# A change to a kernel

A Trainium2 kernel in Tile. Each change is traced through the code before it is run; then its result is given, and at the end why.

## The reference

~~~python
import numpy as np
import jax
import jax.numpy as jnp
def _softmax(x, axis=-1):
    return jax.nn.softmax(x, axis=axis)
def _gelu(x):
    return jax.nn.gelu(x, approximate=True)
def _silu(x):
    return jax.nn.silu(x)
def _sigmoid(x):
    return jax.nn.sigmoid(x)
def _layernorm(x, axis=-1, eps=1e-05):
    m = jnp.mean(x, axis=axis, keepdims=True)
    v = jnp.var(x, axis=axis, keepdims=True)
    return (x - m) / jnp.sqrt(v + eps)
def _scatter_add(tgt, idx, src, axis=0):
    return tgt.at[idx].add(src)
def _segment_sum(src, seg, n):
    return jax.ops.segment_sum(src, seg, n)
kernel_name = 'mk_gnn_resnorm_d1_gnn_r8_b42399'
def setup_inputs(seed: int=0):
    np.random.seed(seed)
    _w = jnp.asarray
    def _rec_inputs():
        import jax
        import jax.numpy as jnp
        _gk = jax.random.key(seed)
        x = -0.000202 + 1 * jax.random.normal(jax.random.fold_in(_gk, 1), (12500, 128), jnp.float32)
        _s = jax.random.randint(jax.random.fold_in(_gk, 2), (200000,), 0, 12500, jnp.int32)
        _d = jax.random.randint(jax.random.fold_in(_gk, 3), (200000,), 0, 12500, jnp.int32)
        _loop = jnp.arange(12500, dtype=jnp.int32)
        src = jnp.concatenate([_s, _d, _loop])
        dst = jnp.concatenate([_d, _s, _loop])
        _o = jnp.argsort(dst, stable=True)
        src = src[_o]
        dst = dst[_o]
        return (x, src, dst)
    x, src, dst = _rec_inputs()
    def _L0_gnn_setup():
        import jax, jax.numpy as jnp
        import numpy as np
        N_NODES = 6250
        N_EDGES = 100000
        IN_FEAT = 128
        OUT_FEAT = 128
        key = jax.random.key(seed)
        ks = jax.random.split(key, 9)
        s = 1.0 / np.sqrt(IN_FEAT)
        return {'x': jax.random.normal(ks[0], (N_NODES, IN_FEAT), dtype=jnp.float32), 'src': jax.random.randint(ks[1], (N_EDGES,), 0, N_NODES), 'dst': jax.random.randint(ks[2], (N_EDGES,), 0, N_NODES), 'W1': jax.random.uniform(ks[3], (IN_FEAT, OUT_FEAT), jnp.float32, -s, s), 'b1': jax.random.uniform(ks[4], (OUT_FEAT,), jnp.float32, -s, s), 'W2': jax.random.uniform(ks[5], (OUT_FEAT, 1), jnp.float32, -s, s), 'b2': jax.random.uniform(ks[6], (1,), jnp.float32, -s, s), 'W4': jax.random.uniform(ks[7], (IN_FEAT, OUT_FEAT), jnp.float32, -s, s), 'b4': jax.random.uniform(ks[8], (OUT_FEAT,), jnp.float32, -s, s)}
    _L0_gnn_all = _L0_gnn_setup()
    _L0_gnn_in = {k: v for k, v in _L0_gnn_all.items() if k in ('W1', 'b1', 'W2', 'b2', 'W4', 'b4')}
    del _L0_gnn_all
    return {'x': x, 'src': src, 'dst': dst, 'L0_gnn_W1': _L0_gnn_in['W1'], 'L0_gnn_b1': _L0_gnn_in['b1'], 'L0_gnn_W2': _L0_gnn_in['W2'], 'L0_gnn_b2': _L0_gnn_in['b2'], 'L0_gnn_W4': _L0_gnn_in['W4'], 'L0_gnn_b4': _L0_gnn_in['b4']}
def reference(x, src, dst, L0_gnn_W1, L0_gnn_b1, L0_gnn_W2, L0_gnn_b2, L0_gnn_W4, L0_gnn_b4):
    import jax
    import jax.numpy as jnp
    def _L0_gnn_ref(x, src, dst, W1, b1, W2, b2, W4, b4):
        import jax, jax.numpy as jnp
        import numpy as np
        N_NODES = 6250
        N_EDGES = 100000
        IN_FEAT = 128
        OUT_FEAT = 128
        n_nodes = x.shape[0]
        theta = x[dst] - x[src]
        w = jax.nn.sigmoid(jax.nn.relu(theta @ W1 + b1) @ W2 + b2)
        w_theta = w * theta
        agg = jax.ops.segment_sum(w_theta, dst, num_segments=n_nodes)
        indeg = jax.ops.segment_sum(jnp.ones((dst.shape[0], 1), x.dtype), dst, num_segments=n_nodes)
        return agg + indeg * (x @ W4 + b4)
    x = _layernorm(x + _L0_gnn_ref(x, src, dst, L0_gnn_W1, L0_gnn_b1, L0_gnn_W2, L0_gnn_b2, L0_gnn_W4, L0_gnn_b4), axis=-1)
    return x
_drawn_inputs = setup_inputs
def setup_inputs(seed=0):
    import zlib
    import numpy as np
    out = dict(_drawn_inputs(seed))
    spreads = {}
    factors = {'L0_gnn_b1': 26.638}
    for name, (base, spread) in spreads.items():
        noise = np.random.default_rng([zlib.crc32(name.encode()), seed]).standard_normal(out[name].shape)
        drawn = base * np.exp(spread * noise) if base else spread * noise
        out[name] = jnp.asarray(drawn.astype(out[name].dtype))
    for name, factor in factors.items():
        out[name] = (out[name] * factor).astype(out[name].dtype)
    return out
~~~

## The kernel

This version passes the check below. Parts that the changes do not touch are left out, as marked.

~~~python
from contextlib import ExitStack, contextmanager
import concourse.bass as bass
import concourse.tile as tile
from concourse import mybir
from concourse.bass import IndirectOffsetOnAxis, ds
from concourse.masks import make_identity
from concourse._compat import with_exitstack
F32 = mybir.dt.float32
BF16 = mybir.dt.bfloat16
F16 = mybir.dt.float16
I32 = mybir.dt.int32
U16 = mybir.dt.uint16
AF = mybir.ActivationFunctionType
OP = mybir.AluOpType
AX = mybir.AxisListType
SP = mybir.EngineType.SP
IN_ORDER = {mybir.EngineType.PE, mybir.EngineType.DVE, mybir.EngineType.Activation}
P = 128
D = 128
K = 8
J = K // 2
# ... lines 22 to 28 stand in the diff
TG = 7
NZ = 7
NW = 4
AHEAD = 4
LB = 6
NH = 8
NX = NH // 2
FIRST = P // K
# ... lines 37 to 60 stand in the diff
NOT = P
EPS = 1e-5
# ... lines 63 to 76 left out
):
    nc = tc.nc
    N = x.shape[0]
    E = src.shape[0]
    E1 = PLAIN * BE
    NS = PLAIN - (E1 - E) // CE
    NF = PLAIN + (E - E1) // CE
# ... lines 84 to 90 stand in the diff
    n0 = len(chunks) * P * TC
    while n0 < N:
        t = max(1, (N - n0) // P)
        p_ = min(P, (N - n0) // t)
        chunks.append((n0, p_, t))
        n0 += p_ * t
    const = ctx.enter_context(tc.tile_pool(name="const", bufs=1))
# ... lines 98 to 104 stand in the diff
    placed = {0: (const.tile([P, K, PLAIN], I32, name="src0"),
                  const.tile([P, K, PLAIN], BF16, name="rel0"),
                  const.tile([P, K, PLAIN], BF16, name="off0"))}
    def set_of(s):
        s0 = 0 if s < PLAIN else PLAIN + (s - PLAIN) // P * P
# ... lines 110 to 115 left out
    def load(i):
        s0, n, full = sets[i]
        es = ep.tile([P, WE], I32, name="es")
        ed = ep.tile([P, CE + 1], I32, name="ed")
# ... lines 120 to 131 left out
        with nc.allow_non_contiguous_dma(reason="each block's first dst"):
            nc.sync.dma_start(bb[:n], bass.AP(
                tensor=dst.tensor, offset=dst.offset + e0, ap=[[SUB * CE, n // SUB], [0, SUB], [1, 1]]))
# ... lines 135 to 141 stand in the diff
        assert used_of[0] <= HT * HB * HS
# ... lines 143 to 148 stand in the diff
            nc.sync.dma_start(base_r[:, c0:c1], bass.AP(
                tensor=dst.tensor, offset=dst.offset + e0, ap=[[0, 1], [step, c1 - c0]]))
    load_bases(0, FIRST)
    wts = const.tile([P, 2, D], F32, name="wts")
    nc.sync.dma_start(wts[:, 0, :], W1)
# ... lines 154 to 167 stand in the diff
    src_g = load_first(src, FIRST, MORE)
    dst_g = load_first(dst, FIRST, MORE)
    ident_b = const.tile([P, P], BF16, name="ident_b")
# ... lines 171 to 173 left out
    iota_p = const.tile([P, 1], F32, name="iota_p")
    nc.gpsimd.iota(iota_p, pattern=[[0, 1]], base=0, channel_multiplier=1,
                   allow_small_or_imprecise_dtypes=True)
# ... lines 177 to 184 stand in the diff
    nc.vector.memset(ones_r, 1.0)
    cps = ctx.enter_context(tc.tile_pool(name="ps_c", bufs=1, space=bass.MemoryType.PSUM))
    fix = cps.tile([P, 512], F32, name="fix")
    iota_f = fix[:, :WB].rearrange("p (o m) -> p o m", o=1)
    own_f = fix[:, WB:WB + D]
# ... lines 190 to 241 stand in the diff
        nc.vector.tensor_scalar(nodes, iota_row[:, :HT], node_c, -1.0, op0=OP.add, op1=OP.mult)
        most = const.tile([P, 1], F32, name="most")
# ... lines 244 to 263 stand in the diff
    def pairs(s):
        return J if s < NF else JT
# ... lines 266 to 278 left out
    def gather(s):
        (src_i, _, _), i = set_of(s)
        for k in slots(s):
# ... lines 282 to 286 left out
            if s < NH and 0 <= at < len(table_steps):
                waits.append((table_steps[at], mybir.DependencyClass.Sync))
            for other, kind in waits:
                tc.add_manual_dep(
                    ins.ins, other.ins.name,
                    mybir.DependencyInfo(kind, mybir.DependencyReason.DATA), reason="gathers' pace")
# ... lines 293 to 302 stand in the diff
    NB = 12 + HR
    bad = const.tile([P, 12 + NB * len(sets)], F32, name="bad")
    nc.vector.memset(bad, 0.0)
    def bases(c0, c1, ps):
# ... lines 307 to 314 stand in the diff
        first = first_c[:, c0:c1]
        nc.vector.tensor_copy(first, pb)
        for h in range(SUB):
# ... lines 318 to 326 stand in the diff
        nc.vector.tensor_copy(bad[:, 0:1], base_c[:, 0:1, 0])
        nc.vector.tensor_scalar(bad[:, 1:2], base_c[:, NK - 1:, 0], -1.0, float(N - WB),
                                op0=OP.mult, op1=OP.add)
# ... lines 330 to 349 left out
        pt = ps.tile([P, 2 * P * G], F32, name="px")[:, :n]
# ... lines 351 to 355 left out
        pt = first_turned(t, ps)
# ... lines 357 to 360 left out
        nc.vector.tensor_tensor(o, pt, spread_k(first_c), op=OP.subtract)
        r = turn_r.rearrange("p (k s) -> p k s", k=K)[:, :, :m]
        nc.vector.tensor_tensor(r, pt, spread_k(base_cs), op=OP.subtract)
# ... lines 364 to 367 left out
    def place(i, scratch, es, ed, bb):
        s0, n, full = sets[i]
        es, ed, bb = es[:n], ed[:n], bb[:n]
        apart, most = hot_c
# ... lines 372 to 386 left out
        t = ep.tile([P, WE], F32, name="et")[:n]
# ... lines 388 to 391 left out
        C = -(-CE // 3)
# ... lines 393 to 406 left out
        v.tensor_sub(b[:, 4:5], b[:, 4:5], c[:, 3:4])
        v.memset(b[:, 5:7], 0.0)
# ... lines 409 to 419 stand in the diff
            left[:, :whole].rearrange("p (a m) -> p a m", m=PM),
            t[:, :whole].rearrange("p (a m) -> p a m", m=PM),
            apart[:n].rearrange("p (o m) -> p o m", o=1).to_broadcast([n, WE // PM, PM]), op=OP.add)
# ... lines 423 to 425 left out
        for r in range(HR):
# ... lines 427 to 442 left out
            hs = hs.rearrange("p (a m) -> p a m", m=HS)
            ti = hs[:, 3, :]
            v.tensor_scalar(ti, top, -float(r * HOT), None, op0=OP.add)
# ... lines 446 to 471 stand in the diff
            m = at.stop - at.start
            pw = scratch()[:n, :P * G]
            odd, count, far_on = pw[:, :m + 1], pw[:, C + 1:C + 1 + m], pw[:, 2 * C + 1:2 * C + 1 + m]
            q = ep.tile([P, P * G], F32, name="eq")[:n]
            keep, out_, mark = (q[:, i * C:i * C + m] for i in range(3))
# ... lines 477 to 491 left out
            v.tensor_scalar(out_, keep, -1.0, 1.0, op0=OP.mult, op1=OP.add)
            v.tensor_tensor_scan(count, out_, most[:n].to_broadcast([n, m]),
                                 c[:, 4:5] if j else 0.0, op0=OP.add, op1=OP.min)
# ... lines 495 to 503 stand in the diff
        v.tensor_scalar(b[:full, 1:2], c[:full, 4:5], -1.0, float(WE - BE), op0=OP.mult, op1=OP.add)
        v.tensor_add(c[:, 14:15], c[:, 14:15], c[:, 4:5])
# ... lines 506 to 526 stand in the diff
        to = ep.tile([P, WE], I32, name="ed")[:n, :BE]
        v.tensor_scalar(to, w[:, :BE], BIG.bit_length() - 1, 2 * NOT - 1,
                        op0=OP.logical_shift_right, op1=OP.bitwise_and)
        to = to.rearrange("p (e h) -> p e h", h=2)
# ... lines 531 to 534 left out
        t = ep.tile([P, WE], F32, name="et")[:n]
        nc.scalar.activation(t[:, :BP], to[:, :, 0], AF.Identity, bias=c[:, 2:3])
# ... lines 537 to 547 stand in the diff
                at = slice(k % J * P, (k % J + 1) * P)
                nc.tensor.transpose(pt[:, k, :], e[:, k // J, at], ident[:n, :n])
# ... lines 550 to 555 left out
    with tc.manual_schedule(engines={SP}), tc.tile_pool(name="work", bufs=2) as wp, tc.tile_pool(
        name="ps_y", bufs=3, space=bass.MemoryType.PSUM
    ) as ps_y, tc.tile_pool(
        name="ps_l", bufs=1, space=bass.MemoryType.PSUM
    ) as ps_l:
        parts, blocks = {}, {}
        carry = [None]
        batch = []
        ready = []
# ... lines 565 to 568 left out
        def wide():
            return ps_l.tile([P, 2 * P * G], F32, name="px")
        def table_load(c):
            n0, np_, m = chunks[c]
# ... lines 573 to 577 left out
        def table_chunk(c, xt):
# ... lines 579 to 585 stand in the diff
                g = at.stop - g0
# ... lines 587 to 589 left out
                xT = next_xT()
                nc.scalar.activation(xT[:, :g, :np_], px[:, at, :np_], AF.Copy)
                py = ps_y.tile([P, G, D], F32, name="y")[:np_, :g]
                pu = ps_l.tile([P, G, D], F32, name="pd")[:np_, :g]
# ... lines 594 to 620 stand in the diff
            with ExitStack() as stack:
# ... lines 622 to 624 left out
        def load_block(b):
            base = nc.values_load(base_b[0:1, b:b + 1], engines=[SP], min_val=0, max_val=N - WB,
                                  skip_runtime_bounds_check_because="base_b is at most N - WB")
# ... lines 628 to 648 stand in the diff
            nc.sync.dma_start(u[:WB], u_d[ds(blocks[b]["base"], WB), :])
# ... lines 650 to 683 stand in the diff
                    pd = ps_l.tile([P, G, P], F32, name="pd")
                    pd = pd.rearrange("p k e -> p (k e)").bitcast(BF16)[:, :G * P]
# ... lines 686 to 707 stand in the diff
                d["y"].append(y)
                if s < NH:
                    px = wide().rearrange("p (k e) -> p k e", e=P)
                    for j in range(J):
                        nc.tensor.transpose(px[:, j, :], rows_of(s)[:, k0 + j, :], ident)
                    xT = next_xT()
# ... lines 714 to 720 stand in the diff
            (_, rel, _), i = set_of(s)
# ... lines 722 to 729 left out
        def logits(s):
            zs = rows_of(s)
            lg = parts[s]["lg"] = wp.tile([P, K, 1], F32, name="lg")
# ... lines 733 to 785 left out
        fetches = []
# ... lines 787 to 790 left out
        fetches = [(*f, i) for i, f in enumerate(fetches)]
# ... lines 792 to 815 left out
            pd = ps_l.tile([P, G, P], F32, name="pd").rearrange("p g e -> p (g e)")[:, :w]
# ... lines 817 to 834 left out
        def hot_rows(b):
            s = b * SUB
# ... lines 837 to 855 stand in the diff
                    accum_out=lg[:, q, :])
            wx = d["wxh"] = wxh_buf[b % len(wxh_buf)]
            nc.scalar.activation(wx[:, :, D:D + 1], lg, AF.Sigmoid, bias=b2_c)
        def hot_weights(b):
# ... lines 860 to 872 stand in the diff
                                    None, op0=OP.is_equal)
        def products(to, terms, first, last):
# ... lines 875 to 880 left out
        def add_up(s):
# ... lines 882 to 886 left out
            terms = [(d["ow"][k // J][:, k % J, :], wx[:, k, :]) for k in range(K)]
# ... lines 888 to 890 left out
        def add_block(b):
            sums_of(b)
            d = blocks[b]
            terms = []
            for s in range(b * SUB, b * SUB + SUB):
# ... lines 896 to 902 stand in the diff
            d = blocks[b]
# ... lines 904 to 920 left out
        def normalize(b):
            d = blocks.pop(b)
# ... lines 923 to 946 stand in the diff
                o = wp.tile([P, D], F32, name="o", bufs=3)
                nc.vector.tensor_scalar(o[:WB], vb, mean, rstd, op0=OP.subtract, op1=OP.mult)
# ... lines 949 to 958 left out
        first = place_first_src(0, FIRST, ps_l, src_f)
# ... lines 960 to 969 left out
        with after(done[0]):
# ... lines 971 to 977 stand in the diff
        steps = [place(0, lambda: where[0](), *load(0)), "k"]
        def advance(kinds, n=1):
            for _ in range(n):
                if steps[0] is None or steps[1] not in kinds:
                    return
                steps[1] = next(steps[0], None)
                if steps[1] is None:
                    steps[0] = None
# ... lines 986 to 994 left out
            place_first_dst(FIRST, MORE, ps_l, dst_g)
# ... lines 996 to 1002 stand in the diff
            for s in (0, 1):
                one_hot(s)
                if s == 0:
                    spread_y(0)
        def early_part(s):
            b, h = divmod(s, SUB)
# ... lines 1009 to 1017 stand in the diff
                if b + 1 < W0:
# ... lines 1019 to 1037 left out
            if h and b:
                normalize(b - 1)
# ... lines 1040 to 1047 stand in the diff
            early_part(s)
        load_u(PLAIN // SUB - 1)
# ... lines 1050 to 1057 left out
        def part(s):
# ... lines 1059 to 1096 left out
            if h == 0:
                if PLAIN // SUB <= b - 1 < NK:
# ... lines 1099 to 1114 stand in the diff
            for s in range(PLAIN, NS + 4):
                part(s)
    bad_i = const.tile([P, 1], I32, name="bad_i")
    with tc.tile_pool(name="post_ps", bufs=1, space=bass.MemoryType.PSUM) as pps:
# ... lines 1119 to 1127 left out
def any_dst(tc, x, out, src, dst, wneg, wts, b1, W2, b2_c, b4, b4_r, ident, iota_row, iota_p, eps_c):
    nc = tc.nc
    N = x.shape[0]
    E = src.shape[0]
    NT = -(-N // P)
    NF = N // P
    NR = (NT + 1) * P
# ... lines 1135 to 1137 left out
    with tc.tile_pool(name="g_dram", bufs=1, space=bass.MemoryType.DRAM) as dram:
        z = dram.tile([NR, 2 * D], F32, name="z")
        acc = dram.tile([NR, AW], F32, name="acc")
        with tc.tile_pool(name="g_pre", bufs=1) as ep:
            ZW = 3 * AW
# ... lines 1143 to 1151 left out
        with tc.tile_pool(name="g_tab", bufs=2) as tp, tc.tile_pool(
# ... lines 1153 to 1171 left out
        with tc.tile_pool(name="gen1", bufs=1) as g1, tc.tile_pool(
            name="gen", bufs=2
        ) as gp, tc.tile_pool(name="gen_ps", bufs=2, space=bass.MemoryType.PSUM) as gps:
# ... lines 1175 to 1178 left out
            b1_r = g1.tile([P, D], F32, name="b1_r")
            w2_r = g1.tile([P, D], F32, name="w2_r")
# ... lines 1181 to 1242 left out
        with tc.tile_pool(name="g_fin", bufs=2) as fp, tc.tile_pool(
# ... lines 1244 to 1295 left out
~~~

## The check

Each version is built for the chip and then run in the instruction-level simulator with its race detector on. The run must end, and the outputs must be finite and agree with the reference within bounds. A version can fail by a data race, a semaphore race, a deadlock, NaN or inf, wrong values, a read of memory that it has not written, or a refusal by the build. The simulator fills memory that was never written with NaN and refuses most reads of bytes that still belong to an earlier tile. Tile gives a tile its slot at its first write; tiles of one tag take their slots in the order in which the code first writes them, while other ready work may be reordered; a deadlock over slots is found when the kernel is built.

## Change 1, to the kernel above

~~~diff
--- before.py
+++ after.py
@@ -22,7 +22,8 @@
 BE = K * P
 SUB = 2
 WB = 96
-SW = 41
+SW = 48
+HALF = 64
 AW = 130
 G = 4
 TC = 8
@@ -37,24 +38,23 @@
 MORE = 6
 PLAIN = FIRST + MORE
 HS = 32
-HR = 6
+HR = 8
 HT = 5
 HB = 16
-HX = HB + 2
+HX = HB
 HK = HR * HS
-HQ = 3
-HP = 64
-HW = HP + HK + HP
+HQ = HK // P
 HOT = P * HT
-LEADS = (0, 2, 6, 8, 10, 14)
+LEADS = (0, 2, 4, 6, 8, 10, 12, 14)
 NU = 4
 BP = J * P
-RW = BP + HW
-NO = 3
-S3 = 3 * SW
-W0 = 5
-LAST = 112
-CE = 1228
+RW = BP + HK
+NO = 2
+NY = 4
+W0 = 4
+TOP = 256
+FLAG = 15
+CE = 1293
 WE = CE + 1
 PM = 31
 BIG = 1 << 16
@@ -84,7 +84,7 @@
     TAIL = E - E1 - (NF - PLAIN) * CE
     NK = NS // SUB
     JT = -(-TAIL // (2 * P))
-    assert HQ * P == SUB * HK and HX % SUB == 0 and PLAIN % SUB == 0
+    assert HK % P == 0 and HX % SUB == 0 and PLAIN % SUB == 0 and SW < HALF and SUB * HALF == P
     assert NS == NF + 1 and NS % SUB == 0 and TAIL <= BE and SUB == 2 and N < BIG
     assert CE - TAIL >= 2 * HR * HS
     chunks = [(n0, P, TC) for n0 in range(0, N - P * TC + 1, P * TC)]
@@ -98,7 +98,6 @@
     dram = ctx.enter_context(tc.tile_pool(name="dram", bufs=1, space=bass.MemoryType.DRAM))
     z = dram.tile([N, 2 * D], F32, name="z")
     u_d = dram.tile([N, D], F32, name="u_d")
-    y3d = dram.tile([3 * N, D], BF16, name="y3d")
     ep = ctx.enter_context(tc.tile_pool(name="edges", bufs=1))
     pp = ctx.enter_context(tc.tile_pool(name="placed", bufs=2))
     sets = [(s0, min(P, NS - s0), min(P, NF - s0)) for s0 in range(PLAIN, NS, P)]
@@ -135,7 +134,7 @@
         return es, ed, bb
     src_f = load_first(src, 0, FIRST)
     of_buf = const.tile([P, HT * HB * HS], F32, name="of")
-    used_of = [2 * SUB * P]
+    used_of = [0]
     def early(n, dtype=F32):
         a = used_of[0]
         used_of[0] = a + -(-n // (2 if dtype == BF16 else 1))
@@ -143,6 +142,9 @@
         t = of_buf[:, a:used_of[0]]
         return t if dtype == F32 else t.bitcast(dtype)
     base_r = early(NS, I32)[0:1, :]
+    x2_buf = [early(D) for _ in range(W0)]
+    for t in x2_buf:
+        nc.vector.memset(t, 0.0)
     def load_bases(c0, c1):
         e0, step = (c0 * BE, BE) if c0 < PLAIN else (E1, CE)
         with nc.allow_non_contiguous_dma(reason="each part's first dst"):
@@ -154,14 +156,16 @@
     dst_f = load_first(dst, 0, FIRST)
     load_bases(FIRST, PLAIN)
     load_bases(PLAIN, NS)
-    ident = const.tile([P, P], F32, name="ident")
+    wni = const.tile([P, 2, D], F32, name="wni")
+    wneg = wni[:, 0, :]
+    ident = wni[:, 1, :]
     make_identity(nc, ident)
     rows = {}
-    for name, v in (("b1_r", b1), ("w2_r", W2), ("b4_r", b4)):
+    for name, v in (("w2_r", W2), ("b4_r", b4)):
         rows[name] = const.tile([P, D], F32, name=name)
         nc.sync.dma_start(
             rows[name], bass.AP(tensor=v.tensor, offset=v.offset, ap=[[0, P], [1, D]]))
-    b4_r, b1_r, w2_r = rows["b4_r"], rows["b1_r"], rows["w2_r"]
+    b4_r, w2_r = rows["b4_r"], rows["w2_r"]
     b2_c = const.tile([P, 1], F32, name="b2_c")
     nc.sync.dma_start(b2_c, bass.AP(tensor=b2.tensor, offset=b2.offset, ap=[[0, P], [1, 1]]))
     nc.sync.dma_start(wts[:, 1, :], W4)
@@ -177,8 +181,6 @@
     lag = const.tile([P, P], F32, name="lag")
     nc.gpsimd.iota(lag, pattern=[[-1, P]], base=0, channel_multiplier=1,
                    allow_small_or_imprecise_dtypes=True)
-    wni = const.tile([P, 2, D], F32, name="wni")
-    wneg = wni[:, 0, :]
     eps_c = const.tile([P, 1], F32, name="eps_c")
     nc.vector.memset(eps_c, EPS)
     ones_r = const.tile([1, P], F32, name="ones_r")
@@ -190,52 +192,27 @@
     w2_b = fix[:, WB + D:WB + 2 * D]
     gate = fix[:, 512 - 2 * K:].rearrange("p (i k) -> p i k", k=K)
     w2_f = w2_r.rearrange("p (o m) -> p o m", o=1)
-    YB = WB + 3
-    oh_all = const.tile([P, NO * RW], BF16, name="oh")
-    assert 2 * BE <= NO * RW
-    y3_buf = [const.tile([P, SUB, D], BF16, name=f"y3{i}") for i in range(4)]
+    oh_all = const.tile([P, NO * RW], F32, name="oh")
+    assert BE <= NO * RW
+    y2_buf = [const.tile([P, D], F32, name=f"y2{i}") for i in range(NY)]
+    for t in y2_buf:
+        nc.vector.memset(t, 0.0)
+        for h in range(SUB):
+            nc.sync.dma_start(t[h * HALF + SW:h * HALF + SW + 1, :], b1.rearrange("(o d) -> o d", o=1))
     away = const.tile([P, 1], F32, name="away")
+    mine = const.tile([P, 1], F32, name="mine")
     def constants():
         nc.vector.tensor_copy(ident_b, ident)
         nc.vector.tensor_scalar_mul(wneg, wts[:, 0, :], -1.0)
-        nc.vector.tensor_copy(wni[:, 1, :], ident)
         nc.scalar.activation(fix[:, :WB], iota_row[:, :WB], AF.Copy)
         nc.scalar.activation(w2_b, w2_r, AF.Copy)
-        nc.vector.memset(oh_all, 1.0)
-        place_c = const.tile([P, 1], F32, name="place_c")
-        third = const.tile([P, 1], I32, name="third")
-        nc.vector.tensor_scalar(third, iota_p, 21846.0, None, op0=OP.mult)
-        nc.vector.tensor_scalar(third, third, 16, None, op0=OP.logical_shift_right)
-        nc.vector.tensor_copy(place_c, third)
-        nc.vector.tensor_scalar(away, place_c, -1.0, None, op0=OP.mult)
-        term = const.tile([P, 1], F32, name="term")
-        nc.vector.scalar_tensor_tensor(term, place_c, -3.0, iota_p, op0=OP.mult, op1=OP.add)
-        used = const.tile([P, 1], F32, name="used")
-        nc.vector.tensor_scalar(used, iota_p, float(S3), -1.0, op0=OP.is_lt, op1=OP.mult)
-        m12 = const.tile([P, 1], F32, name="m12")
-        nc.vector.scalar_tensor_tensor(m12, term, 1.0, used, op0=OP.is_ge, op1=OP.mult)
-        m2 = const.tile([P, 1], F32, name="m2")
-        nc.vector.scalar_tensor_tensor(m2, term, 2.0, used, op0=OP.is_ge, op1=OP.mult)
-        yb_buf = [const.tile([P, D], F32, name=f"yb{i}") for i in range(3)]
-        bh = early(D, BF16)
-        b1_s = early(D)
-        e_c = const.tile([P, 1], F32, name="e_c")
-        nc.vector.memset(b1_s, 0.0)
-        for i in range(3):
-            nc.vector.tensor_copy(bh, b1_r)
-            nc.vector.tensor_scalar(e_c, iota_p, float(WB + i), None, op0=OP.is_equal)
-            nc.vector.scalar_tensor_tensor(b1_s, bh, e_c, b1_s, op0=OP.mult, op1=OP.add)
-            nc.vector.tensor_sub(b1_r, b1_r, bh)
-        for t in yb_buf:
-            nc.vector.tensor_copy(t[WB:, :], b1_s[WB:, :])
-        behind = early(P)
-        nc.vector.memset(behind, -4.0)
-        for i in range(3):
-            nc.vector.tensor_copy(behind[:WB, i:S3:3], lag[:WB, :SW])
-        at = behind[WB:, 3 * SW:3 * SW + 3]
-        nc.vector.tensor_scalar(at, lag[WB:, 3 * SW:3 * SW + 3], float(WB - 3 * SW), 4.25,
-                                op0=OP.is_equal, op1=OP.mult)
-        nc.vector.tensor_scalar(at, at, -4.0, None, op0=OP.add)
+        half = const.tile([P, 1], F32, name="half")
+        nc.vector.tensor_scalar(half, iota_p, float(HALF), -float(HALF), op0=OP.is_ge, op1=OP.mult)
+        nc.vector.tensor_add(half, half, iota_p)
+        nc.vector.tensor_scalar(mine, half, float(SW), None, op0=OP.is_lt)
+        nc.vector.tensor_scalar(away, half, float(SW), -2.0, op0=OP.is_gt, op1=OP.mult)
+        nc.vector.tensor_mul(half, half, mine)
+        nc.vector.tensor_sub(away, away, half)
         nodes = const.tile([P, HT], F32, name="nodes")
         node_c = const.tile([P, 1], F32, name="node_c")
         nc.vector.tensor_scalar(node_c, iota_p, float(HT), None, op0=OP.mult)
@@ -244,20 +221,20 @@
         nc.vector.memset(most, float(SW + HR * HS))
         apart = const.tile([P, PM], F32, name="apart")
         nc.vector.tensor_scalar(apart, iota_row[:, :PM], 2048.0, None, op0=OP.mult)
-        return m12, m2, yb_buf, behind, nodes, (apart, most)
+        return nodes, (apart, most)
     wx_buf = [const.tile([P, K, AW], F32, name=f"wx{i}") for i in range(NW)]
-    wxh_buf = [const.tile([P, HQ, AW], F32, name=f"wxh{i}") for i in range(2)]
+    wxh_buf = [const.tile([P, SUB * HQ, AW], F32, name=f"wxh{i}") for i in range(2)]
     for t in wxh_buf:
         nc.vector.memset(t[:, :, D + 1:], 1.0)
     tabs = const.tile([P, HR, HT, D], F32, name="tabs")
-    y3_tab = tabs.rearrange("p r t d -> p (r t d)").bitcast(BF16)[:, :2 * K * 3 * D]
-    y3_tab = y3_tab.rearrange("p (i t c d) -> p i t c d", i=2, t=K, c=3)
     xT_all = const.tile([P, HX, HK], F32, name="xT")
     xT_flat = xT_all.rearrange("p j e -> p (j e)")
     xT_buf = [xT_flat[:, i * G * P:(i + 1) * G * P].rearrange("p (g e) -> p g e", e=P)
               for i in range(2)]
     us_buf = [xT_flat[:, 2 * G * P + i * TC * D:2 * G * P + (i + 1) * TC * D]
               .rearrange("p (t d) -> p t d", d=D) for i in range(2)]
+    late_at = 2 * G * P + 2 * TC * D
+    assert late_at + 2 * NS <= HX * HK
     hot_src = const.tile([P, NU, HB * HS], F16, name="hot_src")
     hots = {}
     zbuf = [const.tile([P, K, 2 * D], F32, name=f"zbuf{i}") for i in range(NZ)]
@@ -293,10 +270,9 @@
             gathers.append(ins)
     base_b = const.tile([1, NK], I32, name="base_b")
     base_f = early(NS)[0:1, :]
-    first_c = const.tile([P, NS], F32, name="first_c")
-    base_c = const.tile([P, NK, SUB], F32, name="base_c")
+    first_c = xT_flat[:, late_at:late_at + NS]
+    base_c = xT_flat[:, late_at + NS:late_at + 2 * NS].rearrange("p (b h) -> p b h", h=SUB)
     base_cs = base_c.rearrange("p b h -> p (b h)")
-    far = const.tile([P, W0 * SUB], F32, name="far")
     first_b = const.tile([1, NS], I32, name="first_b")
     step_c = const.tile([P, NK], F32, name="step_c")
     nc.vector.memset(step_c[:, 0:1], 0.0)
@@ -307,8 +283,8 @@
         b0, b1_ = c0 // SUB, c1 // SUB
         nc.vector.tensor_scalar(base_b[:, b0:b1_], base_r[:, c0:c1:SUB], float(N - WB), None,
                                 op0=OP.min)
-        nc.vector.tensor_scalar(first_b[:, c0:c1], base_r[:, c0:c1], float(N - SW), 3.0,
-                                op0=OP.min, op1=OP.mult)
+        nc.vector.tensor_scalar(first_b[:, c0:c1], base_r[:, c0:c1], float(N - SW), None,
+                                op0=OP.min)
         nc.vector.tensor_copy(base_f[:, c0:c1], base_r[:, c0:c1])
         pb = ps.tile([P, 2 * P * G], F32, name="px")[:, :c1 - c0]
         nc.tensor.matmul(pb, ones_r, base_f[:, c0:c1], start=True, stop=True)
@@ -318,9 +294,6 @@
             nc.vector.tensor_scalar(base_c[:, b0:b1_, h], first[:, ::SUB],
                                     float(N - WB), None, op0=OP.min)
         nc.vector.tensor_scalar(first, first, float(N - SW), None, op0=OP.min)
-        if c0 == 0:
-            nc.vector.tensor_sub(far, first[:, :W0 * SUB], base_cs[:, :W0 * SUB])
-            nc.vector.memset(far[WB:, :], 0.25)
         lo = max(b0, 1)
         nc.vector.tensor_sub(step_c[:, lo:b1_], base_c[:, lo:b1_, 0], base_c[:, lo - 1:b1_ - 1, 0])
     def check_bases():
@@ -409,11 +382,8 @@
         v.tensor_add(t, t, es)
         yield "k"
         hi = ep.tile([P, HR, HS], F16, name="hi")[:n]
-        hd = ep.tile([P, 2, HW], BF16, name="hd")[:n]
-        hrel = pp.tile([P, HQ, P // SUB], F32, name="hrel")
-        for k, fill in ((0, 0.0), (1, -8.0)):
-            v.memset(hd[:, k, :HP], fill)
-            v.memset(hd[:, k, HP + HK:], fill)
+        hd = ep.tile([P, 2, HK], BF16, name="hd")[:n]
+        hrel = pp.tile([P, P, HQ], BF16, name="hrel")
         key, left = (ep.tile([P, WE], F32, name=k)[:n] for k in ("ed", "ew"))
         whole = WE // PM * PM
         v.tensor_tensor(
@@ -446,26 +416,24 @@
             v.tensor_scalar(hs[:, 0, :], ti, 2047, None, op0=OP.bitwise_and)
             v.tensor_scalar(hs[:, 1, :], ti, BIG.bit_length() - 1, None, op0=OP.logical_shift_right)
             v.tensor_copy(hi[:, r, :], hs[:, 0, :])
-            at = slice(HP + r * HS, HP + (r + 1) * HS)
+            at = slice(r * HS, (r + 1) * HS)
             v.tensor_scalar(hd[:, 0, at], hs[:, 1, :], c[:, 2:3], None, op0=OP.add)
             v.tensor_scalar(hd[:, 1, at], hs[:, 1, :], c[:, 1:2], None, op0=OP.add)
             yield "k" if r < HR - 1 else "s"
-        pt = scratch()[:, :HQ * (P // SUB)].rearrange("p (q j) -> p q j", q=HQ)[:, :, :n // SUB]
-        picks = [[(HP, 0)], [(HP + P, 0), (0, 1)], [(HP + HP, 1)]]
-        for q, terms in enumerate(picks):
-            for a, (c0, h) in enumerate(terms):
-                nc.tensor.matmul(pt[:, q, :], hd[:, 0, c0:c0 + P], ident_b[:n, h:n:SUB],
-                                 start=a == 0, stop=a == len(terms) - 1)
+        pt = scratch()[:, :HQ * P].rearrange("p (q j) -> p q j", q=HQ)[:, :, :n]
+        for q in range(HQ):
+            nc.tensor.matmul(pt[:, q, :], hd[:, 0, q * P:(q + 1) * P], ident_b[:n, :n],
+                             start=True, stop=True)
         if i:
             yield "c"
-        nc.scalar.activation(hrel[:, :, :n // SUB], pt, AF.Copy)
+        nc.scalar.activation(hrel.rearrange("p j q -> p q j")[:, :, :n], pt, AF.Copy)
         hot_s = dram.tile([HR, P, HS], F16, name=f"hot_s{i}")
         rows_d = dram.tile([P, RW], BF16, name=f"off_d{i}")
         nc.sync.dma_start(hot_s[:, :n, :].rearrange("r p e -> p r e"), hi)
         nc.sync.dma_start(rows_d[:n, BP:], hd[:, 1, :])
         hots[s0] = hot_s, hrel, n
         yield "s"
-        w = ep.tile([P, WE], I32, name="ew")[:n]
+        w = ep.tile([P, WE], I32, name="ed")[:n]
         C = -(-WE // 8)
         for j in range(8):
             at = slice(j * C, min(j * C + C, WE))
@@ -495,9 +463,12 @@
             v.tensor_copy(c[:, 4:5], count[:, m - 1:])
             move = out_.bitcast(I32)
             v.tensor_mul(far_on, count, keep)
-            v.scalar_tensor_tensor(keep, count, float(LAST), keep, op0=OP.is_ge, op1=OP.mult)
-            v.scalar_tensor_tensor(move, keep, -float(P + LAST), far_on, op0=OP.mult, op1=OP.add)
+            top_on = mark.bitcast(I32)
+            v.scalar_tensor_tensor(top_on, count, float(TOP), keep, op0=OP.is_ge, op1=OP.mult)
+            v.scalar_tensor_tensor(move, top_on, -float(TOP // 2), far_on, op0=OP.mult, op1=OP.add)
             v.scalar_tensor_tensor(w[:, at], move, 24, w[:, at], op0=OP.logical_shift_left,
+                                   op1=OP.bitwise_or)
+            v.scalar_tensor_tensor(w[:, at], top_on, FLAG, w[:, at], op0=OP.logical_shift_left,
                                    op1=OP.bitwise_or)
             yield "s" if j < 7 else "m"
         v.tensor_reduce(c[:, 14:15], c[:, 6:14], AX.X, OP.add)
@@ -506,21 +477,21 @@
         v.tensor_sub(b[:full, 10:11], c[:full, 14:15], c[:full, 3:4])
         v.tensor_scalar(b[:full, 10:11], b[:full, 10:11], -float(HR * HS + 1), None, op0=OP.add)
         v.tensor_scalar(b[:full, 11:12], b[:full, 10:11], -1.0, None, op0=OP.mult)
-        assert SW + HR * HS < LAST + P
-        for r, m in enumerate([1 << r for r in range(7)] + [LAST]):
-            u = ep.tile([P, WE], I32, name="ew" if r % 2 else "et")[:n]
+        assert SW + HR * HS < TOP + TOP // 2
+        for r, m in enumerate([1 << r for r in range(8)] + [TOP // 2]):
+            u = ep.tile([P, WE], I32, name="et" if r % 2 else "ew")[:n]
             C = 2 * P * G - m
             for c0 in range(0, WE, C):
                 c2 = min(c0 + C + m, WE)
                 c1 = c2 - m
                 bit = scratch().bitcast(I32)[:n, :c2 - c0]
-                v.tensor_scalar(bit, w[:, c0:c2], 7 - r, 31,
+                v.tensor_scalar(bit, w[:, c0:c2], 7 - r if r < 8 else 31 - FLAG, 31,
                                 op0=OP.logical_shift_left, op1=OP.arith_shift_right)
                 v.scalar_tensor_tensor(u[:, c0:c2], bit, -1, w[:, c0:c2],
                                        op0=OP.bitwise_xor, op1=OP.bitwise_and)
                 v.copy_predicated(u[:, c0:c1].bitcast(F32), bit[:, m:m + c1 - c0],
                                   w[:, c0 + m:c1 + m].bitcast(F32))
-                yield "m" if c2 < WE or m < LAST else "k"
+                yield "m" if c2 < WE or r < 8 else "k"
                 if c2 == WE:
                     break
             w = u
@@ -537,11 +508,12 @@
         v.tensor_scalar(t[:, BP:BE], to[:, :, 1], float(NOT), None, op0=OP.is_ge)
         src_i = pp.tile([P, K, P], I32, name="src_i")
         rel = pp.tile([P, K, P], BF16, name="rel")
-        f = ep.tile([P, WE], F32, name="es")[:n]
-        low = w.bitcast(U16).rearrange("p (e h) -> p e h", h=2)[:, :BE, 0]
-        nc.scalar.activation(f[:, :BE], low, AF.Copy)
+        low = ep.tile([P, WE], I32, name="es")[:n, :BE]
+        v.tensor_scalar(low, w[:, :BE], (1 << FLAG) - 1, None, op0=OP.bitwise_and)
+        f = low.bitcast(F32)
+        nc.scalar.activation(f, low, AF.Copy)
         yield "s"
-        ends = f[:, :BE].rearrange("p (e h) -> p h e", h=2)
+        ends = f.rearrange("p (e h) -> p h e", h=2)
         for e, to in ((ends, src_i), (t[:, :BE].rearrange("p (h e) -> p h e", h=2), rel)):
             pt = scratch().rearrange("p (k e) -> p k e", e=P)[:, :, :n]
             for k in range(K):
@@ -579,7 +551,6 @@
             n0, np_, m = chunks[c]
             zt = zbuf[NX + c % 3]
             us = us_buf[c % 2]
-            ys = y3_tab[:np_, c % 2]
             px = wide().rearrange("p (t e) -> p t e", e=P)
             for g0 in range(0, m, G):
                 at = slice(g0, min(g0 + G, m))
@@ -594,27 +565,19 @@
                 for j in range(g):
                     nc.tensor.matmul(py[:, j, :], xT[:, j, :np_], wts[:, 0, :],
                                      start=True, stop=True)
-                nc.tensor.matmul(
-                    pu, ones_r[:, :np_],
-                    b4_r[0:1].rearrange("p (o d) -> p o d", o=1).to_broadcast([1, g, D]),
-                    start=True, stop=False)
                 for j in range(g):
                     pe = nc.tensor.matmul(pu[:, j, :], xT[:, j, :np_], wts[:, 1, :],
-                                          start=False, stop=j == g - 1)
+                                          start=True, stop=True)
                 table_steps.append(pe)
-                nc.scalar.activation(ys[:, at, 0, :], py, AF.Copy)
                 nc.scalar.activation(zt[:np_, at, :D], py, AF.Copy)
-                nc.vector.tensor_sub(py, py, ys[:, at, 0, :])
-                nc.scalar.activation(ys[:, at, 1, :], py, AF.Copy)
-                dve = nc.vector.tensor_sub(ys[:, at, 2, :], py, ys[:, at, 1, :])
-                nc.scalar.activation(us[:np_, at, :], pu, AF.Copy)
+                dve = nc.vector.tensor_tensor(
+                    us[:np_, at, :], pu,
+                    b4_r[:np_].rearrange("p (o d) -> p o d", o=1).to_broadcast([np_, g, D]),
+                    op=OP.add)
             act = nc.scalar.activation(zt[:np_, :m, D:], xt[:np_, :m, :], AF.Copy)
             for to, t in ((z, zt), (u_d, us)):
                 nc.sync.dma_start(
                     to[n0:n0 + np_ * m, :].rearrange("(p t) d -> p t d", t=m), t[:np_, :m, :])
-            nc.sync.dma_start(
-                y3d[3 * n0:3 * (n0 + np_ * m), :].rearrange("(p t c) d -> p t c d", t=m, c=3),
-                ys[:, :m])
             return pe, dve, act
         @contextmanager
         def after(instructions):
@@ -628,21 +591,21 @@
             xw = wp.tile([P, D], F32, name="xw", bufs=5)
             nc.sync.dma_start(xw[:WB], x[ds(base, WB), :])
             blocks[b] = {"base": base, "xw": xw}
-            if b >= W0:
-                y3 = y3_buf[b % len(y3_buf)]
-                for h in range(SUB):
-                    first = nc.values_load(
-                        first_b[0:1, b * SUB + h:b * SUB + h + 1], engines=[SP], min_val=0,
-                        max_val=3 * (N - SW),
-                        skip_runtime_bounds_check_because="first_b is at most 3 (N - SW)")
-                    nc.sync.dma_start(y3[:S3, h, :], y3d[ds(first, S3), :])
-                blocks[b]["y3"] = [y3[:, h, :] for h in range(SUB)]
+            y2 = blocks[b]["y2"] = y2_buf[b % NY]
+            x2 = blocks[b]["x2"] = y2 if b >= W0 else x2_buf[b]
+            for h in range(SUB):
+                first = nc.values_load(
+                    first_b[0:1, b * SUB + h:b * SUB + h + 1], engines=[SP], min_val=0, max_val=N - SW,
+                    skip_runtime_bounds_check_because="first_b is at most N - SW")
+                rows = z[ds(first, SW), :D] if b >= W0 else x[ds(first, SW), :]
+                nc.sync.dma_start(x2[h * HALF:h * HALF + SW, :], rows)
             if b * SUB >= PLAIN:
                 (_, _, rows_d), i = set_of(b * SUB)
-                to_all = wp.tile([P, SUB, RW], BF16, name="to_all")
-                nc.sync.dma_start(
-                    to_all.rearrange("p h e -> p (h e)"),
-                    rows_d[i:i + SUB, :].rearrange("(o h) e -> o (h e)", o=1).to_broadcast([P, SUB * RW]))
+                to_all = wp.tile([P, RW], BF16, name="to_all")
+                for h in range(SUB):
+                    nc.sync.dma_start(
+                        to_all[h * HALF:(h + 1) * HALF, :],
+                        rows_d[i + h:i + h + 1, :].to_broadcast([HALF, RW]))
                 blocks[b]["to_all"] = to_all
         def load_u(b):
             u = blocks[b]["u"] = wp.tile([P, D], F32, name="u", bufs=3)
@@ -650,34 +613,19 @@
         def window(b):
             d = blocks[b]
             pw = wide()
-            nc.tensor.transpose(pw[:, :WB], d["xw"][:WB], ident[:WB, :WB])
+            nc.tensor.transpose(pw[:, :P], d["x2"], ident)
             xwT = wp.tile([P, P], F32, name="xwT", bufs=1)
-            nc.scalar.activation(xwT[:, :WB], pw[:, :WB], AF.Copy)
+            nc.scalar.activation(xwT, pw[:, :P], AF.Copy)
             pw = wide()
-            nc.tensor.matmul(pw[:WB, :D], xwT[:, :WB], wts[:, 0, :], start=True, stop=True)
-            yb = yb_buf[b % len(yb_buf)]
-            nc.scalar.activation(yb[:WB], pw[:WB, :D], AF.Copy)
-            d.update(y3=part_y(b, SUB, yb))
-        def part_y(b, ns, yb):
-            s = b * SUB
-            py = wide()[:, :ns * D].rearrange("p (h d) -> p h d", d=D)
-            for h in range(ns):
-                pick = of_buf[:, h * P:(h + 1) * P]
-                nc.vector.tensor_scalar(pick[:YB], behind[:YB], far[:YB, s + h:s + h + 1], None,
-                                        op0=OP.is_equal)
-                nc.tensor.matmul(py[:, h, :], pick[:YB], yb[:YB], start=True, stop=True)
-            yh, ym = (of_buf[:, (2 + i) * P:(3 + i) * P].bitcast(BF16).rearrange(
-                "p (h d) -> p h d", d=D) for i in range(2))
-            nc.scalar.activation(yh[:, :ns, :], py, AF.Copy)
-            nc.vector.scalar_tensor_tensor(py, yh[:, :ns, :], m12, py, op0=OP.mult, op1=OP.add)
-            nc.scalar.activation(ym[:, :ns, :], py, AF.Copy)
-            y3 = y3_buf[b % len(y3_buf)]
-            nc.vector.scalar_tensor_tensor(y3[:, :ns, :], ym[:, :ns, :], m2, py,
-                                           op0=OP.mult, op1=OP.add)
-            return [y3[:, h, :] for h in range(ns)]
+            nc.tensor.matmul(pw[:, :D], xwT, wts[:, 0, :], start=True, stop=True)
+            for h in range(SUB):
+                at = slice(h * HALF, h * HALF + SW)
+                nc.scalar.activation(d["y2"][at], pw[at, :D], AF.Copy)
         def one_hot(s):
+            b, h = divmod(s, SUB)
             if s < PLAIN:
-                oh = oh_all[:, s % 2 * BE:(s % 2 + 1) * BE]
+                half = slice(h * HALF, (h + 1) * HALF)
+                oh = oh_all[half, :BE]
                 parts[s] = {"oh": oh}
                 (_, _, off), i = set_of(s)
                 for k0 in range(0, K, G):
@@ -686,22 +634,23 @@
                     for k in range(G):
                         nc.tensor.transpose(pd[:, k * P:(k + 1) * P],
                                             off[:, k0 + k, i:i + 1].to_broadcast([P, P]), ident_b)
-                    gap = oh[:S3, k0 * P:(k0 + G) * P]
-                    nc.scalar.activation(gap, pd[:S3], AF.Abs, bias=away[:S3])
+                    gap = oh[:, k0 * P:(k0 + G) * P]
+                    nc.scalar.activation(gap, pd[half], AF.Abs, scale=mine[half], bias=away[half])
                     nc.scalar.activation(gap, gap, AF.Relu, scale=-1.0, bias=1.0)
                 return
+            if h:
+                return
+            at = (b - PLAIN // SUB) % NO * RW
+            oh = oh_all[:, at:at + RW]
+            for i in range(SUB):
+                parts[s + i] = {"oh": oh[i * HALF:(i + 1) * HALF]}
+            nc.scalar.activation(oh, blocks[b]["to_all"], AF.Abs, scale=mine, bias=away)
+            nc.scalar.activation(oh, oh, AF.Relu, scale=-1.0, bias=1.0)
+        def y_of(s):
             b, h = divmod(s, SUB)
-            at = (s - PLAIN) % NO * RW
-            oh = oh_all[:, at:at + RW]
-            if s - PLAIN < NO:
-                nc.vector.memset(oh[:, BP:BP + HP], 0.0)
-                nc.vector.memset(oh[:, RW - HP:], 0.0)
-            parts[s] = {"oh": oh}
-            nc.scalar.activation(oh[:S3], blocks[b]["to_all"][:S3, h, :], AF.Abs, bias=away[:S3])
-            nc.scalar.activation(oh[:S3], oh[:S3], AF.Relu, scale=-1.0, bias=1.0)
+            return blocks[b]["y2"][h * HALF:(h + 1) * HALF, :]
         def spread_y(s):
             d = parts[s]
-            b, h = divmod(s, SUB)
             d["y"] = []
             for k0 in range(0, K if s < PLAIN else J, J):
                 y = ps_y.tile([P, G, D], F32, name="y")
@@ -714,7 +663,7 @@
                     nc.scalar.activation(xT, px[:, :J, :], AF.Copy)
                 for j in range(J if s < PLAIN else pairs(s)):
                     nc.tensor.matmul(y[:, j, :], d["oh"][:, (k0 + j) * P:(k0 + j + 1) * P],
-                                     blocks[b]["y3"][h], start=True, stop=s >= NH)
+                                     y_of(s), start=True, stop=s >= NH)
                     if s < NH:
                         nc.tensor.matmul(y[:, j, :], xT[:, j, :], wneg, start=False, stop=True)
         def one_hot_w(s):
@@ -837,19 +786,19 @@
             px = blocks[b]["px"] = wide()
             px = px.rearrange("p (q i d) -> p q i d", i=2, d=D)
             j = (s - PLAIN) % HX
-            xT = xT_all[:, j:j + SUB, :].rearrange("p j e -> p (j e)")
-            oh0, oh1 = (parts[s + h]["oh"][:, BP:] for h in range(SUB))
-            picks = [[(oh0, HP, 0)], [(oh0, HP + P, 0), (oh1, 0, 1)], [(oh1, HP + HP, 1)]]
-            for q in range(HQ):
-                nc.tensor.matmul(px[:, q], xT[:, q * P:(q + 1) * P], wni, start=True, stop=False)
-                for a, (oh, c0, h) in enumerate(picks[q]):
-                    nc.tensor.matmul(px[:, q, 0, :], oh[:, c0:c0 + P], blocks[b]["y3"][h],
-                                     start=False, stop=a == len(picks[q]) - 1)
+            xT = xT_all[:, j:j + SUB, :]
+            for h in range(SUB):
+                for q in range(HQ):
+                    to = px[:, h * HQ + q]
+                    at = slice(q * P, (q + 1) * P)
+                    nc.tensor.matmul(to, xT[:, h, at], wni, start=True, stop=False)
+                    nc.tensor.matmul(to[:, 0, :], parts[s + h]["oh"][:, BP + q * P:BP + (q + 1) * P],
+                                     y_of(s + h), start=False, stop=True)
         def hot_logits(b):
             d = blocks[b]
             px = d["px"].rearrange("p (q i d) -> p q i d", i=2, d=D)
-            lg = wp.tile([P, HQ, 1], F32, name="lgh")
-            for q in range(HQ):
+            lg = wp.tile([P, SUB * HQ, 1], F32, name="lgh")
+            for q in range(SUB * HQ):
                 h = wp.tile([P, D], F32, name="hh", bufs=1)
                 nc.vector.scalar_tensor_tensor(
                     h, px[:, q, 0, :], 0.0, w2_r, op0=OP.max, op1=OP.mult,
@@ -860,13 +809,15 @@
             d = blocks[b]
             px = d["px"].rearrange("p (q i d) -> p q i d", i=2, d=D)
             wx = d["wxh"]
-            for q in range(HQ):
+            for q in range(SUB * HQ):
                 nc.scalar.activation(wx[:, q, :D], px[:, q, 1, :], AF.Copy, scale=wx[:, q, D:D + 1])
             (_, hrel, _), j = hot_set(b * SUB)
-            d["owh"] = wp.tile([P, HQ, WB], F32, name="owh")
+            n = SUB * HQ
+            d["owh"] = wp.tile([P, n, WB], F32, name="owh")
             nc.vector.tensor_tensor(
-                d["owh"], iota_f.to_broadcast([P, HQ, WB]),
-                hrel[:, :, j // SUB:j // SUB + 1].to_broadcast([P, HQ, WB]), op=OP.is_equal)
+                d["owh"], iota_f.to_broadcast([P, n, WB]),
+                hrel[:, j:j + SUB, :].rearrange("p j (q o) -> p (j q) o", o=1).to_broadcast([P, n, WB]),
+                op=OP.is_equal)
         def shift(b):
             sh = blocks[b]["sh"] = wp.tile([P, P], F32, name="sh")
             nc.vector.tensor_scalar(sh[:WB, :WB], lag[:WB, :WB], step_c[:WB, b:b + 1],
@@ -896,7 +847,7 @@
                 wx = wx_buf[s % NW].rearrange("p (h k) d -> p k h d", h=2)
                 terms += [(parts[s]["ow"][0][:, k, :], wx[:, k]) for k in range(pairs(s))]
                 parts.pop(s)
-            terms += [(d["owh"][:, q, :], d["wxh"][:, q, :]) for q in range(HQ)]
+            terms += [(d["owh"][:, q, :], d["wxh"][:, q, :]) for q in range(SUB * HQ)]
             terms.append((d["sh"][:WB, :WB], carry[0][:WB]))
             products(d["pa"], terms, True, True)
         def total(b):
@@ -923,24 +874,24 @@
             mine = own_f[:WB]
             nc.vector.tensor_sub(mine, mine, d["a"][:WB, :D])
             if not batch:
-                batch.append((wp.tile([P, LB, D], F32, name="v"),
-                              wp.tile([P, LB, 2], F32, name="mv"), []))
-            v, mv, of = batch[0]
+                batch.append((wp.tile([P, LB, 2], F32, name="mv"), []))
+            mv, of = batch[0]
             i = len(of)
+            v = wp.tile([P, D], F32, name="v", bufs=LB + 2)
             nc.vector.scalar_tensor_tensor(
-                v[:WB, i, :], d["u"][:WB], d["deg"], mine, op0=OP.mult, op1=OP.add)
+                v[:WB], d["u"][:WB], d["deg"], mine, op0=OP.mult, op1=OP.add)
             st = wp.tile([P, nc.vector.BN_STATS_DIM], F32, name="st")
-            nc.vector.bn_stats(st[:WB], v[:WB, i, :])
+            nc.vector.bn_stats(st[:WB], v[:WB])
             nc.vector.bn_aggr(mv[:WB, i, :], st[:WB])
-            of.append(d["base"])
+            of.append((d["base"], v))
             left = NK - 1 - b
             if len(of) == LB or left < 3:
                 m = len(of)
                 sd = wp.tile([P, LB], F32, name="sd")
                 nc.scalar.activation(sd[:WB, :m], mv[:WB, :m, 1], AF.Sqrt, bias=eps_c[:WB])
                 nc.vector.reciprocal(sd[:WB, :m], sd[:WB, :m])
-                ready.extend((base, v[:WB, j, :], mv[:WB, j, 0:1], sd[:WB, j:j + 1])
-                             for j, base in enumerate(of))
+                ready.extend((base, vb[:WB], mv[:WB, j, 0:1], sd[:WB, j:j + 1])
+                             for j, (base, vb) in enumerate(of))
                 batch.clear()
             for _ in range(min(1 if left >= 12 else 3, len(ready))):
                 base, vb, mean, rstd = ready.pop(0)
@@ -971,7 +922,7 @@
             bases(0, FIRST, ps_l)
         with after(done[1]):
             place_first_dst(0, FIRST, ps_l, dst_f)
-            m12, m2, yb_buf, behind, nodes, hot_c = constants()
+            nodes, hot_c = constants()
         fetch(0)
         fetch(1)
         where = [lambda: ps_l.tile([P, P * G], F32, name="pa")]
@@ -996,7 +947,7 @@
         for t in wx_buf:
             nc.vector.memset(t[:, :, D + 1:], 1.0)
         where[0] = wide
-        turns = {s0 - P + AHEAD: i for i, (s0, _, _) in enumerate(sets) if i}
+        turns = {max(s0 - P - 2 * AHEAD, PLAIN): i for i, (s0, _, _) in enumerate(sets) if i}
         edges = {}
         with after(done[9]):
             window(0)
@@ -1009,9 +960,9 @@
             if s == NH:
                 tables()
             advance("ksm", 3 if s < PLAIN - 5 else 120)
-            now = s - (PLAIN - 9)
-            due = fetches[now:now + 1] if 0 <= now < HR else []
-            for f in due + [f for f in fetches[HR:] if max(f[0] - 10, PLAIN - 9 + HR) == s]:
+            now = 2 * (s - (PLAIN - 7))
+            due = fetches[now:now + 2] if 0 <= now < HR else []
+            for f in due + [f for f in fetches[HR:] if max(f[0] - 10, PLAIN - 3) == s]:
                 hot_load(f)
             if h == 0:
                 fetch(b + 2)
@@ -1040,8 +991,8 @@
             for f in due + [f for f in fetches[HR:] if f[0] - 5 == s]:
                 hot_tiles(f, 0, HT)
                 hot_out(f, hot_products(f))
-            if s + 3 >= PLAIN:
-                one_hot(s + 3)
+            if s + 2 >= PLAIN:
+                one_hot(PLAIN + 2 * h)
             if s == PLAIN - 2:
                 hot_rows(PLAIN // SUB)
         for s in range(PLAIN):
@@ -1099,16 +1050,16 @@
                     add_block(b - 1)
                 if b < NK:
                     where[0] = lambda: blocks[b]["px"]
-                    advance("ksm")
+                    advance("ksm", 1 + (steps[1] == "m"))
                 if PLAIN // SUB <= b - 2 < NK:
                     normalize(b - 2)
                 advance("c")
-                for t in range(s + 3, min(s + 5, NS)):
-                    one_hot(t)
+                if s + 4 < NS:
+                    one_hot(s + 4)
                 if b + 1 < NK:
                     hot_rows(b + 1)
             else:
-                advance("k", 1 + b % 2)
+                advance("k", 2)
                 if PLAIN // SUB <= b - 1 < NK:
                     total(b - 1)
         with tc.manual_schedule(engines=IN_ORDER):
~~~

### Trace

1. Inventory, in diff order.
 - Constants: SW 48, HALF 64, HR 8 (HK 256, HQ 2), HX = HB = 16 (was HB + 2), eight LEADS, NO 2, NY 4, W0 4, TOP 256, FLAG 15, CE 1293.
 - DRAM: `y3d` is removed.
 - Early space: `used_of` starts at 0; `x2_buf` lies in `of_buf`.
 - `ident` becomes a view of `wni`.
 - `oh_all` becomes F32, and `y2_buf` gets zeros plus a b1 row.
 - `constants` builds `mine` and `away`.
 - `first_c` and `base_c` move into `xT_flat`.
 - `place`: hrel layout, w in tag "ed", a ninth shift round.
 - Table chunk: no triple split; the bias is added on the vector engine.
 - `load_block`, `window`, `one_hot`, `spread_y` use 64-row halves.
 - Hot rows: four groups instead of three.
 - `normalize`: v is one tile per block, bufs 8.
 - Schedule: `turns`, `due`, one-hot lead, `advance` counts.

2. Sizes. E = 412500 and PLAIN = 22, so E1 = 22528 and 389972 edges remain. 389972 / 1293 gives 301 whole parts and TAIL 779. NS = 324, NF = 323, NK = 162, JT = 4. CE - TAIL = 514 >= 512. The asserts on NS, TAIL and HK % P hold. `late_at` = 1024 + 2048 = 3072, plus 648 is 3720, inside 16 * 256 = 4096.

3. Does the 64-row one-hot select correctly? Rows below SW: mine = 1, away = -row, so Relu(1 - |off - row|) is one on the match. Row 48: mine = 0 and away = 0, which gives 1 and selects the b1 row placed by `t[h * HALF + SW:h * HALF + SW + 1, :]`. Rows 49..63: away = -2 gives 0, and `y2_buf` was zeroed there. Operands start at partition 0 or 64 on both sides, which are legal array row positions, and both are F32. All 64 rows are written before the matmul.

4. `window`: x2 is memset whole, then 48 rows of x per half are loaded. The full transpose reads zeros elsewhere, so no NaN enters. The two activations write only rows 0..47 and 64..111 of y2, so the bias rows survive. For b >= 4 the DMA writes the same rows from z, a tracked tile.

5. Hot PSUM groups: `px` is 1024 F32, two banks, with four groups of 256. The first matmul of each group has start=True and its accumulating matmul follows at once, before the next group in that bank opens. The Trainium skill's PSUM page says the later start clears bits over the bank, not data; the earlier group is finished by then. This holds.

6. Shifts: the largest displacement is 48 + 256 = 304. At count >= 256 the move field holds count - 128, at most 176, eight bits. Bit 15 carries the flag, and src < 12500 needs 14 bits. Rounds 0..7 read bits 24..31 through `7 - r`, and round 8 reads bit 15 through `31 - FLAG`. `(1 << FLAG) - 1` strips the flag. The ninth round ends in "ew" again, before "ed", "et" and "es" are taken anew. Whether `key` is still read while w takes "ed" is in lines left out.

7. One-hot ring: at s = 20, `one_hot(PLAIN + 2 * h)` writes 768 columns of both halves; s = 21 writes columns 768..1535. The old ring of three likewise overwrote s and s + 1 (with s + 3, s + 4), which fits a spread already issued for both. `hot_rows(11)` at s = 20 finds parts 22 and 23 defined.

8. `normalize`: v has 8 slots. A batch of six becomes ready, one leaves per block, and the live count stays near six. No slot cycle appears.

9. The xT ring: `j = (s - PLAIN) % HX` with HX now 16. A hot batch serves HB = 16 parts (of_buf holds HB * HS columns for each of the HT values of t). With leads 0, 2, .. 14 the batches of different groups appear to be staggered, so a group's second batch begins as early as part PLAIN + 2. Its full batch would cover parts 24..39, that is slots 2..15 and then 0, 1. Under the old HX of 18 those were slots 2..17, leaving 0 and 1 alone.

10. When is that batch written? The kept line `for f in due + [f for f in fetches[HR:] if f[0] - 5 == s]` calls `hot_out` in the early loop, so f[0] = 24 is written at s = 19. The first reader of slots 0 and 1 is `hot_rows(PLAIN // SUB)` at s = 20. Slots 0 and 1 of that group would then already hold columns for parts 38 and 39.

11. Does a steady trip agree? Assume the same distance of 5 in `part`, whose line is left out. At s = f0 - 5 the hot rows issued reach part f0 - 3. A ring of 18 overwrites parts f0 - 18 .. f0 - 3, exactly the consumed ones. A ring of 16 overwrites f0 - 16 .. f0 - 1, two of them unread. The removed + 2 thus looks like the margin for this lead. Tile orders the accesses as the code gives them, so no race is reported: the reader simply gets later parts' source columns.

12. The other new alias: `first_c` and `base_c` occupy slots 12 to 14 of the same ring. Their printed readers (`bases`, `place_first_dst`) come before the early loop reaches the hot batches at s = 15. `check_bases`' call site is left out.

13. Weighing: the selection, the shifts, the PSUM groups and the v slots hold. The first fault met is the ring HX = HB with `hot_out` still five parts ahead. It would replace finite x columns by other finite x columns, changing messages of some hot edges beyond the bounds. The batch bounds are in lines left out, so this rests on the leads, the old + 2 and the printed `f[0] - 5`. Forecast: wrong values, with a pass possible if the batches are laid out otherwise.

Verdict before the run: it gives wrong values (chance of passing: 42 in 100).

### Result

The version produced NaN or inf.

~~~text
NonfiniteError: ed_2659 has 179 nan elements, 0.13669965786901273%
~~~

## Trying a fix

The message reports 179 NaN in an `ed` tile. Its percentage implies 130944 = 128 * 1023 elements, the first chunk of shift round 0: `copy_predicated` reads `w[:, c0 + m:c1 + m].bitcast(F32)`, and `w` now has tag `ed`. Displacements 127 and 255 put seven ones in bits 24..30. When bit 23 of the destination field is also set, the eight exponent bits are all ones, so the word is NaN (Inf for a zero mantissa). The old code subtracted from `LAST` = 112 on, keeping those seven bits at most 121. `TOP = 256` with plain binary below it removed that guard. A repair must keep the low seven move bits below 127 up to displacement 304. Recoding does this at the source and protects all nine rounds.

~~~diff
--- before.py
+++ after.py
@@ -53,5 +53,5 @@
 NY = 4
 W0 = 4
-TOP = 256
+TOP = 224
 FLAG = 15
 CE = 1293
@@ -466,4 +466,6 @@
             top_on = mark.bitcast(I32)
             v.scalar_tensor_tensor(top_on, count, float(TOP), keep, op0=OP.is_ge, op1=OP.mult)
+            v.scalar_tensor_tensor(keep, count, float(TOP // 2), keep, op0=OP.is_ge, op1=OP.mult)
+            v.scalar_tensor_tensor(far_on, keep, float(P - TOP // 2), far_on, op0=OP.mult, op1=OP.add)
             v.scalar_tensor_tensor(move, top_on, -float(TOP // 2), far_on, op0=OP.mult, op1=OP.add)
             v.scalar_tensor_tensor(w[:, at], move, 24, w[:, at], op0=OP.logical_shift_left,
@@ -479,5 +481,5 @@
         v.tensor_scalar(b[:full, 11:12], b[:full, 10:11], -1.0, None, op0=OP.mult)
         assert SW + HR * HS < TOP + TOP // 2
-        for r, m in enumerate([1 << r for r in range(8)] + [TOP // 2]):
+        for r, m in enumerate([1 << r for r in range(7)] + [TOP // 2] * 2):
             u = ep.tile([P, WE], I32, name="et" if r % 2 else "ew")[:n]
             C = 2 * P * G - m
~~~

Bit 7 and the flag each stand for 112. Counts 112..223 store count + 16, counts 224..304 store count - 96, so the low seven bits never exceed 111 and the exponent cannot fill. Subtractions grow with count, so moves stay free of collisions; 304 is below 336, and chunk counts stay equal. The main risk is a fault the early stop hid: step 9's ring of `HX = HB` may still give wrong values. Chance of passing: 52 in 100.

The patched version passed the check.

The run confirms that the recoding cures the NaN, and that the ring of step 9, feared in the forecast, did not take the outputs beyond the bounds here; the patched version was not run on a chip. It costs two more vector instructions per chunk of moves and gives up only the plain binary code below 256; the flag, the ninth round and the reach of 304 stay. "A repair must keep the low seven move bits below 127" is too strong: only words with bit 23 set need it.

## Why change 1 failed

The rule is the check's: no NaN on the way. A packed integer word read as float32 falls under it, although nothing computes with it as a float. Before the change the jump in the stored count at `LAST` protected these lines. Which words carry bit 23 is not printed. Whether a predicated fp32 copy on a chip keeps NaN payloads was not run, so harm there is unclear.

The trace in hindsight. Step 6 left the deciding question out. It said "the largest displacement is 48 + 256 = 304" and checked that the bits decode, and its numbers hold, but it treated the words as plain integers. It never asked what they are as float32, although the kept line `w[:, c0 + m:c1 + m].bitcast(F32)` reads them so. Listing the bytes would have shown it: the removed `float(LAST)` with `-float(P + LAST)` jumped from 111 to 128 and stopped at 249 for 41 + 192 = 233, and `float(TOP)` has no such jump.

Steps 9 to 11 and 13 predicted that `HX = HB` overwrites unread hot columns. The patched version keeps that line, as well as `f[0] - 5`, and its values agree with the reference, so the predicted fault does not show. Those steps assumed how a batch's sixteen parts are laid out and, in `part`, when they are written. Step 13 also took the removed + 2 as a needed margin without a line that shows it. It counted the shifts among the parts that hold, which repeats the miss of step 6, and so its forecast of wrong values named the wrong kind of failure.

To carry over. When a change widens, moves or recodes a bit field in integer words that some instruction reads through a float32 bitcast, list the field's values and check that none, with the bits beside it, can fill the exponent bits with ones; a constant that skips such values may be a guard.
